# A change to a kernel

A Trainium2 kernel in Tile. Each change is traced through the code before it is run; then its result is given, and at the end why.

## The inputs

The reference program's inputs, by name, type and shape:

~~~text
x: float32 [6250, 128]
src: int32 [106250]
dst: int32 [106250]
edge_weight: float32 [106250]
L0_gnn_W1l: float32 [128, 128]
L0_gnn_b1l: float32 [128]
L0_gnn_W1r: float32 [128, 128]
L0_gnn_W2l: float32 [128, 128]
L0_gnn_b2l: float32 [128]
L0_gnn_W2r: float32 [128, 128]
L1_gnn_W_conv: float32 [128, 64]
L1_gnn_b_conv: float32 [64]
L1_gnn_W_lin: float32 [64, 128]
L1_gnn_b_lin: float32 [128]
L2_gnn_W1: float32 [128, 128]
L2_gnn_b1: float32 [128]
L2_gnn_W2: float32 [128, 128]
L2_gnn_b2: float32 [128]
L3_gnn_batch_ptr: int32 [11]
L3_gnn_W: float32 [3, 4, 128, 128]
L3_gnn_bias: float32 [3, 128]
L3_gnn_gamma: float32 [3, 128]
L3_gnn_beta: float32 [3, 128]
~~~

## The kernel

This version passes the check below. Parts that the changes do not touch are left out, as marked.

~~~python
from contextlib import ExitStack
import concourse.bass as bass
import concourse.tile as tile
from concourse import mybir
from concourse._compat import with_exitstack
from concourse.bass import ds
from concourse.masks import make_identity
F32 = mybir.dt.float32
BF16 = mybir.dt.bfloat16
FR = mybir.dt.float32r
U8 = mybir.dt.uint8
F16 = mybir.dt.float16
# ... lines 13 to 20 left out
P = 128
N = 6250
E = 106250
D = 128
DH = 64
NW = -(-N // P)
# ... lines 27 to 30 left out
J = 48
CW = 512
WPC = CW // P
RUNS = [(6, 4), (3, 3), (4, 4)]
SHAPE = [n for count, n in RUNS for _ in range(count)]
START = [sum(SHAPE[:c]) for c in range(len(SHAPE))]
NC = len(SHAPE)
KD = 17
# ... lines 39 to 41 left out
NEAR = 3
ND = 9
GW = range(START[ND], NW)
NG = len(GW)
PAIRS = [slice(w, min(w + 2, NW)) for w in GW[::2]]
KX = 2
KG = KD + KX
G_ROOM = P + KX * P // KD
RPP = -(-(ROWS + P + KX * P // KD + 1) // P)
L = RPP * KD
SLOTS, LOADS, STEP, HOTS, GROUP = 30, 12, 2, 5, 4
GROUPS = -(-KG // HOTS)
F_KEY, F_DST = 0, KD + 2 * J
F_CELL, F_LOW, F_W = F_DST + KD, F_DST + 2 * KD, F_DST + 3 * KD
# ... lines 56 to 66 left out
BASE = [START[c] * P * NW * P for c in range(NC)] + [NW * P * NW * P]
# ... lines 68 to 76 left out
def load_weights(nc, a, const, work, ps, ident, tags):
# ... lines 78 to 84 left out
    def transposed(name, ap):
        raw = work.tile([P, P], F32, name="raw", tag=tags[0])
        nc.scalar.dma_start(raw[:], ap)
        pt = ps.tile([P, P], F32, name="pt", tag=tags[1])
# ... lines 89 to 115 left out
def kernel_body(ctx: ExitStack, tc: tile.TileContext, a: dict, out: bass.AP):
    nc = tc.nc
    top = ctx.enter_context(tc.tile_pool(name="top", bufs=1))
    dram = ctx.enter_context(tc.tile_pool(name="dram", bufs=1, space=DRAM))
    ident = top.tile([P, P], F32, name="ident")
# ... lines 121 to 143 left out
    with tc.tile_pool(name="setup", bufs=1) as setup, \
            tc.tile_pool(name="ps_setup", bufs=2, space=PSUM) as ps:
# ... lines 146 to 190 left out
        dst = setup.tile([P, L + 2 * J], F32, name="dst")
# ... lines 192 to 206 left out
        nc.vector.tensor_reduce(dmin[:], by_row(dst[:, main]), AX.X, ALU.min)
        nc.vector.tensor_reduce(dmax[:], by_row(dst[:, main]), AX.X, ALU.max)
# ... lines 209 to 223 left out
        clow = setup.tile([P, NG], F32, name="clow")
        nc.gpsimd.iota(clow[:], pattern=[[P, NG]], base=GW[0] * P, channel_multiplier=0,
                       allow_small_or_imprecise_dtypes=True)
        ctop = setup.tile([P, NG], F32, name="ctop")
# ... lines 228 to 232 left out
        nc.vector.tensor_scalar(wor[:], row[:], -1.0, float(P * RPP + 1), op0=ALU.mult, op1=ALU.add)
        def rows(t):
            return t[:].unsqueeze(1).to_broadcast([P, NG, RPP])
        def regions(t):
            return t[:].unsqueeze(2).to_broadcast([P, NG, RPP])
        meets = setup.tile([P, NG, RPP], F32, name="meets")
        m2 = setup.tile([P, NG, RPP], F32, name="m2")
        ends = setup.tile([P, 2 * NG + 1], F32, name="ends")
# ... lines 241 to 244 left out
        nc.vector.tensor_reduce(ends[:, :NG], m2[:], AX.X, ALU.max)
        nc.vector.tensor_mul(m2[:], meets[:], rows(row))
        nc.vector.tensor_reduce(ends[:, NG:2 * NG], m2[:], AX.X, ALU.max)
        nc.vector.tensor_reduce(ends[:, 2 * NG:], odd[:, 0:5], AX.X, ALU.max)
        n = 2 * NG + 1
        et = ps.tile([P, P], F32, name="et")
        nc.tensor.transpose(et[:n, :], ends[:], ident[:])
# ... lines 252 to 254 left out
        nc.tensor.matmul(eb[:, :n], most[:].to_broadcast([n, P]), ident[:n, :n], start=True, stop=True)
        nc.vector.tensor_scalar(first[:], eb[:, :NG], -1.0, float(P * RPP), op0=ALU.mult, op1=ALU.add)
        nc.vector.tensor_scalar_min(first[:], first[:], float(ROWS))
        span = setup.tile([P, NG], F32, name="span")
        nc.vector.tensor_sub(span[:], eb[:, NG:2 * NG], first[:])
        nc.vector.tensor_scalar(span[:], span[:], float(G_ROOM), None, op0=ALU.is_gt)
        nc.vector.tensor_reduce(odd[:, 5:6], span[:], AX.X, ALU.max)
        nc.vector.tensor_tensor(odd[:, 5:6], odd[:, 5:6], eb[:, 2 * NG:n], op=ALU.max)
# ... lines 263 to 265 left out
    with tc.If(go == 1) as fork:
        usual_way(tc, a, out, dram, ident, part, first, keys, recs, edges, counts, weights, fills, empty)
    with fork.Else():
        general_way(tc, a, out, dram, ident, part)
@with_exitstack
def usual_way(ctx, tc, a, out, dram, ident, part, first, keys, recs, edges, counts, weights, fills, empty):
    nc = tc.nc
    const = ctx.enter_context(tc.tile_pool(name="const", bufs=1))
    tabs = ctx.enter_context(tc.tile_pool(name="tabs", bufs=1))
    work = ctx.enter_context(tc.tile_pool(name="work", bufs=2))
    ps_acc = ctx.enter_context(tc.tile_pool(name="ps_acc", bufs=2, space=PSUM))
    ps = ctx.enter_context(tc.tile_pool(name="ps", bufs=4, space=PSUM))
    ident8 = const.tile([P, P], U8, name="ident8")
    nc.vector.tensor_copy(ident8[:], ident[:])
# ... lines 280 to 282 left out
    eps = const.tile([P, 1], F32, name="eps")
    nc.vector.memset(eps[:], LN_EPS)
# ... lines 285 to 291 left out
    nc.vector.tensor_add(stacked[:], ident[:, :DH], ident[:, DH:])
    wt = load_weights(nc, a, early, work, ps, ident, ("y", "pp"))
    def new(name, n, d=D):
        return work.tile([P, n, d], F32, name=name, tag=name)
    def table(name, room, dt=F32):
        return tabs.tile([P, NW, D], dt, name=name, tag=f"room{room}")
    STEPS = 7
    def columns_room(tag):
        room = tabs.tile([P, NW // STEPS, STEPS * CW], U8, name="slots", tag=tag)
        while True:
            for i in range(NW // STEPS):
                yield room[:, i]
    def split(hi, lo, x):
        nc.scalar.copy(hi, x)
        nc.vector.tensor_sub(lo, x, hi.bitcast(F32))
    def bank():
        return ps.tile([P, CW], F32, name="pp", tag="pp")
    def turned(x, d=D):
        n = x.shape[1]
        pt = bank()
        for j in range(n):
            nc.tensor.transpose(pt[:d, j * P:(j + 1) * P], x[:, j, :], ident[:])
        t = work.tile([P, CW], F32, name="xT", tag="xT")
        nc.scalar.copy(t[:d, :n * P], pt[:d, :n * P])
        return t[:d]
    def times(n, xt, w, d=D):
        pm = bank()
        for j in range(n):
            nc.tensor.matmul(pm[:, j * d:(j + 1) * d], xt[:, j * P:(j + 1) * P], w, start=True, stop=True)
# ... lines 321 to 323 left out
    def per_feature(b, n):
        return b[:].unsqueeze(1).to_broadcast([P, n, b.shape[1]])
    def norm(dst, y):
        n = y.shape[1]
        st = work.tile([P, WPC, 6], F32, name="st")
        mv = work.tile([P, WPC, 2], F32, name="mv")
        for j in range(n):
            nc.vector.bn_stats(st[:, j, :], y[:, j, :])
            nc.vector.bn_aggr(mv[:, j, :], st[:, j, :])
        rs = work.tile([P, WPC], F32, name="rs")
        nc.scalar.activation(rs[:, :n], mv[:, :n, 1], AF.Sqrt, bias=eps[:, 0:1])
        nc.vector.reciprocal(rs[:, :n], rs[:, :n])
        for j in range(n):
            nc.vector.tensor_scalar(dst[:, j, :], y[:, j, :], mv[:, j, 0:1], rs[:, j:j + 1],
                                    op0=ALU.subtract, op1=ALU.mult)
    def columns(t, c, mat, dt, step, s0):
        cw, s1 = width(c), min(s0 + step, NW)
# ... lines 341 to 348 left out
    def accumulator():
        return ps_acc.tile([P, CW], F32, name="acc")
    def counted_sum(pool, c, parts, turns, own=False, wide_bufs=3, slots=None, since=0, until=NW, also=None):
        cw, acc, todo, t = width(c), accumulator(), [], None
        step = STEPS
        for s in range(since, until):
            r = (s - since) % step
            if r == 0:
                t = next(slots) if slots is not None else pool.tile([P, step * CW], U8, name="cols", tag="cols")
                t = columns(t, c, counts, U8, min(step, until - s), s)
                if own:
                    for j, w in enumerate(windows_of(c)):
                        if s <= w < min(s + step, until):
                            loop = t[:, (w - s) * cw + j * P:(w - s) * cw + (j + 1) * P]
                            nc.vector.tensor_tensor(loop, loop, ident8[:], op=ALU.add)
            if not todo:
                n, engine = turns[0]
                turns.append(turns.pop(0))
                wide = pool.tile([P, n * CW], FR, name=f"wide{engine}", tag=f"wide{engine}", bufs=wide_bufs)
                n = min(n, step - r, until - s)
                copy = nc.vector.tensor_copy if engine == "v" else nc.scalar.copy
                copy(wide[:, :n * cw], t[:, r * cw:(r + n) * cw])
                todo = [wide[:, i * cw:(i + 1) * cw] for i in range(n)]
            cols = todo.pop(0)
            for into, of_block, begin, end in [(acc, parts, since, until)] + ([also] if also else []):
# ... lines 374 to 379 left out
        return acc
    def sums_room():
        return work.tile([P, CW], F32, name="agg", tag="agg")
    def evicted(acc, cw, more=None):
        if more is not None:
            nc.vector.tensor_add(more[:, :cw], acc[:, :cw], more[:, :cw])
            return more
        t = sums_room()
        nc.scalar.copy(t[:, :cw], acc[:, :cw])
        return t
    scattered = {}
    kept = ctx.enter_context(tc.tile_pool(name="kept", bufs=1))
# ... lines 392 to 401 left out
    def both(hi, lo):
        return lambda s: [hi[:, s, :], lo[:, s, :]]
    KNOWN, AHEAD = START[ND], 8
    halves = {c: dram.tile([P, width(c)], F32, name=f"half{c}") for c in range(1, NC)}
    early_parts = {c: dram.tile([P, width(c)], F32, name=f"early{c}") for c in range(AHEAD)}
# ... lines 407 to 409 left out
    def fetched_sums(part):
        t = sums_room()
        nc.scalar.dma_start(t[:, :part.shape[1]], part[:])
        return t
    def mean_conv(c, acc, wl, more=None):
        n, ws = of(c)
        po = times(n, evicted(acc, width(c), more), wl)
        y = new("y", n)
        nc.vector.tensor_tensor(y[:], po, per_node(invdeg, ws, D), op=ALU.mult)
        return y
    def plus_product(y, x, w, bias):
        n = y.shape[1]
        nc.vector.tensor_add(y[:], y[:], times(n, turned(x), w))
        nc.vector.tensor_add(y[:], y[:], per_feature(bias, n))
# ... lines 424 to 428 left out
    def scatter(mat, dt, vals, i):
# ... lines 430 to 432 left out
        for k in range(KD):
            ins = nc.gpsimd.indirect_dma_start(
                out=mat[:], out_offset=bass.IndirectOffsetOnAxis(ap=celli[:, i, k:k + 1], axis=0),
                in_=vals[:, i, k:k + 1], in_offset=None,
                bounds_check=mat.shape[0] - 1, oob_is_err=False).ins
# ... lines 438 to 443 left out
            mine.append(in_line(ins))
            yield ins
        queue.append(mine[-1])
    class Paced:
        PRODUCTS, GROUP, FIRST = 3.4, 8, 80
# ... lines 449 to 456 left out
        def product(self, ins, n):
            self.products += n
            if self.todo and self.products >= self.begun * self.PRODUCTS:
                self.begun += self.GROUP
                self.some(self.GROUP, ins)
# ... lines 462 to 465 left out
    t0hi, t0lo, t1lo = table("t00", 0, FR), table("t01", 1, FR), table("t11", 3, FR)
    x = table("x", 2)
    load_nodes(nc.scalar, x, slice(0, NW))
    with tc.tile_pool(name="counted", bufs=2) as counted, tc.tile_pool(name="cells", bufs=1) as cells, \
            tc.tile_pool(name="hots", bufs=2) as hots, \
            tc.tile_pool(name="ps_half", bufs=1, space=PSUM) as ps_half, \
            tc.tile_pool(name="ps_deg", bufs=1, space=PSUM) as ps_deg:
# ... lines 473 to 484 left out
        def cell(i, m):
            c0, c1 = chunks_near(i)[0], chunks_near(i)[-1]
            dst, source = m[:, F_DST:F_DST + KD], m[:, F_CELL:F_CELL + KD]
            mine = m[:, F_KEY + J:F_KEY + J + KD].unsqueeze(2).to_broadcast([P, KD, J])
            same = hots.tile([P, KD, J], BF16, name="same", bufs=1)
            before = hots.tile([P, KD, J], BF16, name="before", bufs=1)
            f1 = work.tile([P, KD], F32, name="f1")
            f2 = work.tile([P, KD], F32, name="f2")
            f3 = work.tile([P, KD], F32, name="f3")
            low = work.tile([P, KD], I32, name="low")
# ... lines 495 to 501 left out
            nc.vector.tensor_reduce(f1[:], same[:], AX.X, ALU.add)
            nc.vector.tensor_scalar_add(cval[:, i, :], f1[:], 1.0)
            nc.vector.scalar_tensor_tensor(f2[:], source, float(width(c0)), dst, op0=ALU.mult, op1=ALU.add)
            nc.vector.tensor_sub(f2[:], f2[:], m[:, F_LOW:F_LOW + KD])
            nc.vector.tensor_scalar_add(f2[:], f2[:], float(BASE[c0] - START[c0] * P))
            if c0 < c1:
                turn, step = START[c1] * P, BASE[c1] - BASE[c0] - (START[c1] - START[c0]) * P
                f4 = work.tile([P, KD], F32, name="f4")
                if width(c0) == width(c1):
                    nc.vector.tensor_scalar(f4[:], dst, float(turn), float(step), op0=ALU.is_ge, op1=ALU.mult)
                else:
                    f5 = work.tile([P, KD], F32, name="f5")
                    nc.vector.tensor_scalar(f5[:], source, float(width(c1) - width(c0)), float(step),
                                            op0=ALU.mult, op1=ALU.add)
                    nc.vector.scalar_tensor_tensor(f4[:], dst, float(turn), f5[:], op0=ALU.is_ge, op1=ALU.mult)
                nc.vector.tensor_add(f2[:], f2[:], f4[:])
            if (i + 1) * P > ROWS:
                nc.vector.scalar_tensor_tensor(f3[:], dst, float(NOWHERE), f3[:], op0=ALU.is_ge, op1=ALU.add)
            nc.vector.scalar_tensor_tensor(celli[:, i, :], f3[:], FAR, f2[:], op0=ALU.mult, op1=ALU.max)
            nc.vector.tensor_copy(low[:], m[:, F_LOW:F_LOW + KD])
            nc.vector.tensor_tensor(celli[:, i, :], celli[:, i, :], low[:], op=ALU.bitwise_or)
            nc.vector.tensor_scalar_add(dloc[:], dst, -float(near(i)[0] * P))
            if i in dense:
                ew = hots.tile([P, KD, J], F32, name="ew", bufs=1)
                nc.vector.tensor_tensor(ew[:], same[:], beside(m[:, F_W + 1:F_W + 1 + KD]), op=ALU.mult)
                nc.vector.tensor_reduce(f1[:], ew[:], AX.X, ALU.add)
# ... lines 528 to 536 left out
        def degrees(i):
            acc = ps_deg.tile([4, NEAR * P], F32, name="pd")
            dloc, lw = degs.pop(i)
            for k in range(KD):
                oh = hots.tile([P, NEAR * P], BF16, name="oh", bufs=8)
                nc.vector.tensor_scalar(oh[:], iota[:], dloc[:, k:k + 1], None, op0=ALU.is_equal)
                nc.tensor.matmul(acc[:], lw[:, k, :], oh[:], start=k == 0, stop=k == KD - 1)
            t = cells.tile([4, NEAR * P], F32, name="degT")
            nc.scalar.copy(t[:], acc[:])
            pt = bank()
            for j in range(NEAR):
                nc.tensor.transpose(pt[:, 4 * j:4 * j + 4], t[:, j * P:(j + 1) * P], ident[:4, :4])
            here = sums_deg[:, near(i)[0]:near(i)[-1] + 1, :]
            nc.vector.tensor_add(here, here, pt[:, :4 * NEAR].rearrange("p (n d) -> p n d", d=4))
        def norms(c):
            n, ws = of(c)
            g = sums_deg[:, ws, :]
            h = work.tile([P, WPC], F32, name="degh")
            h2 = work.tile([P, WPC], F32, name="degh2")
            nc.vector.tensor_scalar_max(h[:, :n], g[:, :, 3], 1.0)
            nc.vector.reciprocal(invdeg[:, ws], h[:, :n])
            nc.vector.tensor_scalar_add(h[:, :n], g[:, :, 3], 1.0)
            nc.scalar.activation(h[:, :n], h[:, :n], AF.Sqrt)
            nc.vector.reciprocal(dinv[:, ws], h[:, :n])
# ... lines 561 to 563 left out
            nc.scalar.activation(h[:, :n], h[:, :n], AF.Sqrt)
            nc.vector.reciprocal(h[:, :n], h[:, :n])
            nc.vector.scalar_tensor_tensor(dinvw[:, ws], h2[:, :n], 0.0, h[:, :n], op0=ALU.is_gt, op1=ALU.mult)
# ... lines 567 to 569 left out
        def fetch_chunk(c):
            fetched.update((i, fetch(i)) for i in fresh(c, seen))
            seen.update(fetched)
        def count_cells(c):
            for i in fresh(c, counted_blocks):
                cell(i, fetched.pop(i))
                for _ in scatter(counts, U8, cval, i):
                    pass
                counted_blocks.add(i)
# ... lines 579 to 586 left out
        t1hi = table("t10", 2, FR)
# ... lines 588 to 590 left out
        for c in range(NC):
# ... lines 592 to 600 left out
            if c > 0:
                also = ps_half.tile([P, CW], F32, name="half"), both(t1hi, t1lo), 0, START[c]
            acc = counted_sum(counted, c, both(t0hi, t0lo), [(2, "s")], slots=slots, also=also)
            if c > 0:
                nc.scalar.dma_start(halves[c][:], evicted(also[0], width(c))[:, :width(c)])
            x = new("h", n)
            nc.vector.tensor_add(x[:], t0hi[:, ws].bitcast(F32), t0lo[:, ws].bitcast(F32))
            y = mean_conv(c, acc, wt["w1l"][:])
            plus_product(y, x[:], wt["w1r"][:], wt["b1l"])
# ... lines 610 to 612 left out
            plus_product(x, h[:], wt["w2r"][:], wt["b2l"])
            nc.scalar.dma_start(bases[c][:], x[:])
            for e in range(2 * (c - ND + 1), 2 * (c - ND + 2)):
                if 0 <= e < AHEAD:
                    half = fetched_sums(halves[e]) if e > 0 else None
                    acc = counted_sum(counted, e, both(t1hi, t1lo), [(2, "s")], slots=slots,
                                      since=START[e], until=KNOWN)
                    nc.scalar.dma_start(early_parts[e][:], evicted(acc, width(e), half)[:, :width(e)])
# ... lines 621 to 624 left out
    gsrc = kept.tile([P, NG, KG], I32, name="gsrc")
    gdst = kept.tile([P, NG, KG], F32, name="gdst")
    gwgt = kept.tile([P, NG, KG], F32, name="gwgt")
    at = kept.tile([P, NG, 1 + KX], I32, name="gat")
    for i, w in enumerate(GW):
        begin = first[:, i:i + 1]
        nc.vector.tensor_scalar_add(at[:, i, 0:1], begin, part[:, 0:1])
        more = work.tile([P, 1], F32, name="more")
        nc.vector.tensor_scalar(more[:], begin, float(P), float(KD), op0=ALU.add, op1=ALU.mult)
        for j in range(KX):
            nc.vector.tensor_scalar(at[:, i, 1 + j:2 + j], more[:], part[:, 0:1], float(j * P),
                                    op0=ALU.add, op1=ALU.add)
    def gathered_edges(i, behind):
        m = kept.tile([P, NR], F32, name="gm", bufs=2)
        e = kept.tile([P, KX, 3], F32, name="ge", bufs=2)
        for t, table_of, j in [(m[:], recs, 0)] + [(e[:, j, :], edges, 1 + j) for j in range(KX)]:
            queue.append(in_line(nc.gpsimd.indirect_dma_start(
# ... lines 642 to 644 left out
        for ins in (nc.vector.tensor_scalar_add(gdst[:, i, :KD], m[:, R_DST:R_DST + KD], low),
                    nc.vector.tensor_copy(gsrc[:, i, :KD], m[:, R_CELL:R_CELL + KD]),
                    nc.vector.tensor_copy(gwgt[:, i, :KD], m[:, R_W:R_W + KD]),
                    nc.vector.tensor_scalar_add(gdst[:, i, KD:], e[:, :, 0], low),
                    nc.vector.tensor_copy(gsrc[:, i, KD:], e[:, :, 1]),
                    nc.vector.tensor_copy(gwgt[:, i, KD:], e[:, :, 2])):
            tc.add_manual_dep(ins.ins, behind.name, ORDER, reason="nothing waits for a fetch")
    wt |= load_hop_weights(nc, a, ctx.enter_context(tc.tile_pool(name="const2", bufs=1)))
    nc.vector.tensor_copy(wt["wk"][:, 12], ident[:])
    turns = [(2, "v"), (2, "s"), (2, "v"), (1, "s")]
    xr = tabs.tile([P, NW, D], F32, name="xr", tag="xr")
    with tc.tile_pool(name="counted2", bufs=2) as counted:
        t2 = table("t2", 0, FR)
        slots = columns_room("room1")
        for c in range(NC):
            n, ws = of(c)
            nc.scalar.dma_start(xr[:, ws], bases[c][:])
            half = fetched_sums(early_parts[c] if c < AHEAD else halves[c])
            acc = counted_sum(counted, c, both(t1hi, t1lo), turns, slots=slots,
                              since=KNOWN if c < AHEAD else START[c])
            y = mean_conv(c, acc, wt["w2l"][:], half)
            nc.vector.tensor_add(y[:], y[:], xr[:, ws])
            norm(xr[:, ws], y)
            pm = times(n, turned(xr[:, ws]), wt["wconv"][:], DH)
            u = new("u", n, DH)
            nc.vector.tensor_tensor(u[:], pm, per_node(dinv, ws, DH), op=ALU.mult)
            split(t2[:, ws, :DH], t2[:, ws, DH:], u[:])
        def sym_conv(c, sums, bias, d=D):
            n, ws = of(c)
            r = new("y", n, d)
            nc.vector.tensor_tensor(r[:], sums, per_node(dinv, ws, d), op=ALU.mult)
            nc.vector.tensor_add(r[:], r[:], per_feature(bias, n))
            return r
        def next_parts(c, hi, lo, x):
            n, ws = of(c)
            u = new("u", n)
            nc.vector.tensor_tensor(u[:], x, per_node(dinv, ws, D), op=ALU.mult)
            split(hi[:, ws], lo[:, ws], u[:])
        def summed(c, parts, w):
            return times(SHAPE[c], evicted(counted_sum(counted, c, parts, turns, own=True), width(c)), w)
        t3 = table("t30", 2, FR), table("t31", 3, FR)
        for c in range(NC):
            n, ws = of(c)
            agg = evicted(counted_sum(counted, c, lambda s: [t2[:, s, :]], turns, own=True,
                                      slots=slots), width(c))
            pr = bank()
            for j in range(n):
                nc.tensor.matmul(pr[:, j * DH:(j + 1) * DH], agg[:, j * P:(j + 1) * P], stacked[:],
                                 start=True, stop=True)
            r = sym_conv(c, pr[:, :n * DH].rearrange("p (n d) -> p n d", d=DH), wt["bconv"], DH)
            nc.vector.tensor_scalar_max(r[:], r[:], 0.0)
            po = times(n, turned(r, DH), wt["wlin"][:])
            y = new("h", n)
            nc.vector.tensor_tensor(y[:], po, per_feature(wt["blin"], n), op=ALU.add)
            nc.vector.tensor_add(y[:], y[:], xr[:, ws])
            norm(xr[:, ws], y)
            next_parts(c, *t3, xr[:, ws])
        t4 = table("t40", 0, FR), table("t41", 1, FR)
        for c in range(NC):
            n, ws = of(c)
            r = sym_conv(c, summed(c, both(*t3), wt["g1"][:]), wt["gb1"])
            nc.vector.tensor_scalar_max(r[:], r[:], 0.0)
            next_parts(c, *t4, r[:])
        hop_out, hid = table("hop", 2), table("hid", 3)
        residual = dram.tile([P, NW, D], F32, name="residual")
        stored = [dram.tile([P * NW, D], F32, name=f"stored{i}") for i in range(2)]
        def store(ws, i, t):
            nc.scalar.dma_start(stored[i].rearrange("(p w) d -> p w d", p=P)[:, ws, :], t[:, ws])
        paced.rest()
        LATE = NC - -(-NG // 2)
        for c in range(NC):
            n, ws = of(c)
            r = sym_conv(c, summed(c, both(*t4), wt["g2"][:]), wt["gb2"])
            nc.vector.tensor_add(r[:], r[:], xr[:, ws])
            norm(xr[:, ws], r)
            nc.scalar.dma_start(residual[:, ws, :], xr[:, ws])
            po = times(n, turned(xr[:, ws]), wt["wk"][:, 0])
            nc.vector.tensor_tensor(hid[:, ws], xr[:, ws], per_feature(wt["bias0"], n), op=ALU.add)
            nc.vector.tensor_add(hid[:, ws], hid[:, ws], po)
            last = nc.vector.tensor_tensor(hop_out[:, ws], xr[:, ws], per_node(dinvw, ws, D), op=ALU.mult)
            store(ws, 0, hop_out)
            for i in range(2 * (c - LATE), 2 * (c - LATE) + 2):
                if 0 <= i < NG:
                    gathered_edges(i, last.ins)
    early_pool.__exit__(None, None, None)
    ohs = ctx.enter_context(tc.tile_pool(name="ohs", bufs=3))
# ... lines 731 to 755 stand in the diff
                pm, m = bank(), min(2, n - b)
# ... lines 757 to 808 stand in the diff
            idle = False
            while not idle:
                while self.begun and self.begun[0][0] is None:
                    self.begun.pop(0)
                while self.ends and len(self.begun) < 2:
                    self.begun.append([self.ends.pop(0), self.clock])
                idle = True
                for one in self.begun:
                    if one[0] and one[1] <= self.clock:
                        spent, wait = next(one[0], (0.0, None))
                        self.clock += spent
# ... lines 820 to 830 stand in the diff
                    in_offset=bass.IndirectOffsetOnAxis(ap=gsrc[:, i, k:k + 1], axis=0))
                self.pool += self.PACE
                self.lands.append(self.pool + self.LAND)
                self.asked += 1
        def slot(self, g):
            return (self.h * NG * KG + g) % SLOTS
        def hot(self, g):
            i, q = divmod(g % (NG * GROUPS), GROUPS)
            ks = slice(q * HOTS, min((q + 1) * HOTS, KG))
            m = ks.stop - ks.start
            oh = ohs.tile([P, HOTS, P], FR, name="oh")
# ... lines 842 to 880 stand in the diff
                self.turn()
                self.clock += 0.1
        def hop(self, h):
            for c in range(ND):
                cw, acc, t = width(c), accumulator(), None
                for s in range(NW):
                    self.wait(lambda: (h - 1, s) in self.when)
                    if s % STEP == 0:
                        t = columns(weighed[self.loads % 2][:, self.loads // 2 % (LOADS // 2), :], c, weights, F32, STEP, s)
                        self.loads += 1
                    nc.tensor.matmul(acc[:, :cw], tables[h][:, s, :], t[:, s % STEP * cw:(s % STEP + 1) * cw],
                                     start=s == 0, stop=s == NW - 1)
                    self.clock += self.DENSE * cw / CW
                    self.turn()
# ... lines 895 to 901 stand in the diff
        stream.wait(lambda: stream.h == 9 and not stream.ends and not any(one[0] for one in stream.begun))
def edge_rows(ap):
    return ap[J:J + P * G_RPP * K].rearrange("(p r k) -> p r k", p=P, k=K)
@with_exitstack
def general_way(ctx, tc, a, out, top_dram, ident, part):
    nc = tc.nc
    const = ctx.enter_context(tc.tile_pool(name="g_const", bufs=1))
    msgs = ctx.enter_context(tc.tile_pool(name="g_msgs", bufs=16))
    hots = ctx.enter_context(tc.tile_pool(name="g_hots", bufs=8))
    work = ctx.enter_context(tc.tile_pool(name="g_work", bufs=3))
    loop = ctx.enter_context(tc.tile_pool(name="g_loop", bufs=2))
    ps_sum = ctx.enter_context(tc.tile_pool(name="g_ps_sum", bufs=2, space=PSUM))
    ps_deg = ctx.enter_context(tc.tile_pool(name="g_ps_deg", bufs=1, space=PSUM))
    ps_t = ctx.enter_context(tc.tile_pool(name="g_ps_t", bufs=2, space=PSUM))
    ps_mm = ctx.enter_context(tc.tile_pool(name="g_ps_mm", bufs=2, space=PSUM))
    dram = ctx.enter_context(tc.tile_pool(name="g_dram", bufs=2, space=DRAM))
    iota = const.tile([P, P], F32, name="iota")
    nc.gpsimd.iota(iota[:], pattern=[[1, P]], base=0, channel_multiplier=0,
                   allow_small_or_imprecise_dtypes=True)
    wlow = const.tile([P, NW], F32, name="wlow")
    nc.gpsimd.iota(wlow[:], pattern=[[P, NW]], base=0, channel_multiplier=0,
                   allow_small_or_imprecise_dtypes=True)
    eps = const.tile([P, 1], F32, name="eps")
    nc.vector.memset(eps[:], LN_EPS)
    first = const.tile([P, NW], F32, name="first")
    npass = const.tile([P, 1], I32, name="npass")
    recs = dram.tile([P * G_RPP, G_NF * K], F32, name="g_recs", bufs=1)
    with tc.tile_pool(name="g_setup", bufs=1) as setup:
        src_sb = setup.tile([P, G_RPP, K], I32, name="src_sb")
        dst_sb = setup.tile([P, G_RPP, K], I32, name="dst_sb")
        rec = setup.tile([P, G_RPP, G_NF, K], F32, name="rec")
        nc.sync.dma_start(dst_sb[:], edge_rows(a["dst"]))
        nc.scalar.dma_start(src_sb[:], edge_rows(a["src"]))
        nc.sync.dma_start(rec[:, :, 2, :], edge_rows(a["edge_weight"]))
        nc.vector.tensor_copy(rec[:, :, 1, :], dst_sb[:])
        nc.scalar.copy(rec[:, :, 0, :], src_sb[:])
        nc.vector.memset(rec[:, :, 3, :], 1.0)
        nc.sync.dma_start(recs.rearrange("(p r) c -> p (r c)", p=P),
                          rec.rearrange("p r f k -> p (r f k)"))
        dmin = setup.tile([P, G_RPP], F32, name="dmin")
        dmax = setup.tile([P, G_RPP], F32, name="dmax")
        nc.vector.tensor_reduce(dmin[:], rec[:, :, 1, :], AX.X, ALU.min)
        nc.vector.tensor_reduce(dmax[:], rec[:, :, 1, :], AX.X, ALU.max)
        wtop = setup.tile([P, NW], F32, name="wtop")
        nc.vector.tensor_scalar_add(wtop[:], wlow[:], float(P))
        row = setup.tile([P, G_RPP], F32, name="row")
        nc.gpsimd.iota(row[:], pattern=[[1, G_RPP]], base=1, channel_multiplier=G_RPP,
                       allow_small_or_imprecise_dtypes=True)
        wor = setup.tile([P, G_RPP], F32, name="wor")
        nc.vector.tensor_scalar(wor[:], row[:], -1.0, float(P * G_RPP + 1), op0=ALU.mult, op1=ALU.add)
# ... lines 952 to 965 left out
        et = ps_t.tile([P, P], F32, name="pt")
        nc.tensor.transpose(et[:2 * NW, :], ends[:], ident[:])
# ... lines 968 to 970 left out
        nc.tensor.matmul(eb[:, :2 * NW], top[:].to_broadcast([2 * NW, P]), ident[:2 * NW, :2 * NW],
                         start=True, stop=True)
        nc.vector.tensor_scalar(first[:], eb[:, :NW], -1.0, float(P * G_RPP), op0=ALU.mult, op1=ALU.add)
# ... lines 974 to 979 left out
        nc.vector.tensor_scalar(mosti[:], most[:], 1.0, float(P - 1), op0=ALU.max, op1=ALU.add)
# ... lines 981 to 986 left out
    wt = load_weights(nc, a, const, work, ps_t, ident, ("m0", "pt"))
    wt |= load_hop_weights(nc, a, const)
    wk = wt["wk"]
    xr = const.tile([P, NW, D], F32, name="xr")
    hid = const.tile([P, NW, D], F32, name="hid")
# ... lines 992 to 999 left out
    def chunks(pt, pd, table, d, src, dl, rec, weighted, begun):
        for k in range(K):
# ... lines 1002 to 1005 left out
            oh = hots.tile([P, P], F32, name="oh")
            if weighted:
                nc.vector.tensor_scalar(oh[:], iota[:], dl[:, k:k + 1], rec[:, 2, k:k + 1],
                                        op0=ALU.is_equal, op1=ALU.mult)
            else:
                nc.vector.tensor_scalar(oh[:], iota[:], dl[:, k:k + 1], None, op0=ALU.is_equal)
            s, e = k == 0 and not begun, k == K - 1
            nc.tensor.matmul(pt, oh[:], m[:], start=s, stop=e)
            if pd is not None:
                nc.tensor.matmul(pd, oh[:], rec[:, 2:4, k], start=s, stop=e)
    def edge_sum(table, d, after, weighted=False, degrees=False):
# ... lines 1017 to 1021 left out
        with tc.For_i(0, passes):
            nc.vector.tensor_scalar(rows[:], rows[:], float(P), float(G_ROWS), op0=ALU.add, op1=ALU.min)
            with tc.For_i(0, NW) as w:
# ... lines 1025 to 1035 left out
                nc.vector.tensor_scalar(dl[:], rec[:, 1, :], low[:, 0:1], None, op0=ALU.subtract)
                pt = ps_sum.tile([P, D], F32, name="ps")
                pd = ps_deg.tile([P, 2], F32, name="pd") if degrees else None
                chunks(pt[:, :d], pd[:] if degrees else None, table, d, src, dl, rec, weighted, False)
                here = more[:, ds(w, 1), :d].rearrange("p o d -> p (o d)")
                nc.vector.tensor_add(here, here, pt[:, :d])
# ... lines 1042 to 1046 left out
    def turned(x, d=D):
        pt = ps_t.tile([P, P], F32, name="pt")
        nc.tensor.transpose(pt[:d, :], x, ident[:])
        t = work.tile([P, P], F32, name="xT", bufs=4)
        nc.scalar.copy(t[:d, :], pt[:d, :])
        return t[:d, :]
    def times(*pairs, d=D):
        pm = ps_mm.tile([P, D], F32, name="pm")
        for i, (xt, w) in enumerate(pairs):
            nc.tensor.matmul(pm[:, :d], xt, w, start=i == 0, stop=i == len(pairs) - 1)
        return pm[:, :d]
    def scaled(dst, x, col):
        nc.scalar.activation(dst, x, AF.Copy, scale=col)
    def inv_sqrt(dst, x, bias=0.0):
        root = work.tile([P, 1], F32, name="root")
        nc.scalar.activation(root[:], x, AF.Sqrt, bias=bias)
        nc.vector.reciprocal(dst, root[:])
    def norm(dst, y):
        st = work.tile([P, 6], F32, name="st")
        nc.vector.bn_stats(st[:], y)
        mv = work.tile([P, 2], F32, name="mv")
        nc.vector.bn_aggr(mv[:], st[:])
        rs = work.tile([P, 1], F32, name="rs")
        inv_sqrt(rs[:], mv[:, 1:2], eps[:, 0:1])
        nc.vector.tensor_scalar(dst, y, mv[:, 0:1], rs[:, 0:1], op0=ALU.subtract, op1=ALU.mult)
    def table(d=D):
        return dram.tile([NW * P, d], F32, name=f"table{d}")
    def store(t, w, x):
        nc.sync.dma_start(t[w * P:(w + 1) * P, :], x)
    def new(name, d=D):
        return work.tile([P, d], F32, name=name)
    def mean_conv(w, sums, wl, wr, bias, x):
        m = new("m0")
        scaled(m[:], sums, invdeg[:, w:w + 1])
        po = times((turned(m[:]), wl[:]), (turned(x), wr[:]))
        y = new("y0")
        nc.vector.tensor_add(y[:], po, bias[:])
        return y
    def after_0a(w, sums, degs):
# ... lines 1086 to 1088 left out
        nc.vector.reciprocal(invdeg[:, one], cnt[:, 0:1])
# ... lines 1090 to 1096 left out
        y = mean_conv(w, sums, wt["w1l"], wt["w1r"], wt["b1l"], xr[:, w])
        nc.vector.tensor_scalar_max(hid[:, w], y[:], 0.0)
        store(t0, w, hid[:, w])
    def after_0b(w, sums, _):
        y = mean_conv(w, sums, wt["w2l"], wt["w2r"], wt["b2l"], hid[:, w])
        nc.vector.tensor_add(y[:], y[:], xr[:, w])
        norm(xr[:, w], y[:])
        scaled(hid[:, w, :DH], times((turned(xr[:, w]), wt["wconv"][:]), d=DH), dinv[:, w:w + 1])
        store(t1, w, hid[:, w, :DH])
    def sym_conv(w, sums, bias, d=D):
        s = new("s1", d)
        nc.vector.tensor_add(s[:], sums, hid[:, w, :d])
        r = new("r1", d)
        nc.vector.scalar_tensor_tensor(r[:], s[:], dinv[:, w:w + 1], bias[:], op0=ALU.mult, op1=ALU.add)
        return r
    def after_1(w, sums, _):
        r = sym_conv(w, sums, wt["bconv"], DH)
        nc.vector.tensor_scalar_max(r[:], r[:], 0.0)
        po = times((turned(r[:], DH), wt["wlin"][:]))
        y = new("y1")
        nc.vector.tensor_add(y[:], po, wt["blin"][:])
        nc.vector.tensor_add(y[:], y[:], xr[:, w])
        norm(xr[:, w], y[:])
        scaled(hid[:, w], times((turned(xr[:, w]), wt["g1"][:])), dinv[:, w:w + 1])
        store(t2, w, hid[:, w])
    def after_2a(w, sums, _):
        r = sym_conv(w, sums, wt["gb1"])
        nc.vector.tensor_scalar_max(r[:], r[:], 0.0)
        scaled(hid[:, w], times((turned(r[:]), wt["g2"][:])), dinv[:, w:w + 1])
        store(t3, w, hid[:, w])
    def layer_start(w, l, h):
        po = times((turned(h), wk[:, 4 * l]))
        nc.vector.tensor_add(hid[:, w], h, wt[f"bias{l}"][:])
        nc.vector.tensor_add(hid[:, w], hid[:, w], po)
        u = new("u")
        scaled(u[:], h, dinvw[:, w:w + 1])
        store(hop_out, w, u[:])
    def after_2b(w, sums, _):
        r = sym_conv(w, sums, wt["gb2"])
        nc.vector.tensor_add(r[:], r[:], xr[:, w])
        norm(xr[:, w], r[:])
        layer_start(w, 0, xr[:, w])
    def after_3(l, k):
        def after(w, sums, _):
            xk = new("xk")
            scaled(xk[:], sums, dinvw[:, w:w + 1])
            po = times((turned(xk[:]), wk[:, 4 * l + k]))
            nc.vector.tensor_add(hid[:, w], hid[:, w], po)
            if k < 3:
                u = new("u")
                scaled(u[:], xk[:], dinvw[:, w:w + 1])
                store(hop_out, w, u[:])
                return
            h = new("h3")
            norm(h[:], hid[:, w])
            nc.vector.tensor_mul(h[:], h[:], wt[f"gamma{l}"][:])
            nc.vector.tensor_add(h[:], h[:], wt[f"beta{l}"][:])
# ... lines 1154 to 1159 left out
            norm(o[:], h[:])
# ... lines 1161 to 1179 left out
_INS = [
    "x", "src", "dst", "edge_weight",
# ... lines 1182 to 1186 left out
_FILL = {"src": 0, "dst": NOWHERE, "edge_weight": 0}
def kernel(**inputs):
    import concourse.bacc as bacc
    import numpy as np
    from concourse.bass_utils import run_bass_kernel_spmd
    nc = bacc.Bacc("TRN2", target_bir_lowering=False, num_devices=1)
    arrays, args = {}, {}
    for name in _INS:
# ... lines 1195 to 1198 left out
        args[name] = nc.dram_tensor(f"in_{name}", v.shape, mybir.dt.from_np(v.dtype), kind="ExternalInput").ap()
# ... lines 1200 to 1204 left out
~~~

## The check

Each version is built for the chip and then run in the instruction-level simulator with its race detector on. The run must end, and the outputs must be finite and agree with the reference within bounds. A version can fail by a data race, a semaphore race, a deadlock, NaN or inf, wrong values, a read of memory that it has not written, or a refusal by the build. The simulator fills memory that was never written with NaN and refuses most reads of bytes that still belong to an earlier tile. Tile gives a tile its slot at its first write; tiles of one tag take their slots in the order in which the code first writes them, while other ready work may be reordered; a deadlock over slots is found when the kernel is built.

## Change 1, to the kernel above

~~~diff
--- before.py
+++ after.py
@@ -731,25 +731,55 @@
     ps_g = ctx.enter_context(tc.tile_pool(name="ps_g", bufs=2, space=PSUM))
     fetched_rows = ohs.tile([P, SLOTS, D], F32, name="rows", bufs=1)
     weighed = [tabs.tile([P, LOADS // 2, STEP * CW], F32, name="weighed", tag=tag) for tag in ("room1", "xr")]
+    def turned_slowly(x, now):
+        n = x.shape[1]
+        pt = bank()
+        for j in range(n):
+            nc.tensor.transpose(pt[:, j * P:(j + 1) * P], x[:, j, :], ident[:])
+        yield n * now.TURN, 0.6
+        xt = work.tile([P, CW], F32, name="xT", tag="xT")
+        nc.scalar.copy(xt[:, :n * P], pt[:, :n * P])
+        yield 0.0, 1.2
+        return xt
+    def norm_slowly(dst, y, now):
+        n = y.shape[1]
+        st = work.tile([P, WPC, 6], F32, name="st")
+        mv = work.tile([P, WPC, 2], F32, name="mv")
+        for j in range(n):
+            nc.vector.bn_stats(st[:, j, :], y[:, j, :])
+            nc.vector.bn_aggr(mv[:, j, :], st[:, j, :])
+            yield 0.0, 0.7
+        rs = work.tile([P, WPC], F32, name="rs")
+        nc.scalar.activation(rs[:, :n], mv[:, :n, 1], AF.Sqrt, bias=eps[:, 0:1])
+        yield 0.0, 0.7
+        nc.vector.reciprocal(rs[:, :n], rs[:, :n])
+        for j in range(n):
+            nc.vector.tensor_scalar(dst[:, j, :], y[:, j, :], mv[:, j, 0:1], rs[:, j:j + 1],
+                                    op0=ALU.subtract, op1=ALU.mult)
+            yield 0.0, 0.6
     def hop_end(h, ws, acc, t, now, gathered):
         l, k = h // 3, h % 3 + 1
         n = ws.stop - ws.start
+        step = 0.4 + 0.2 * n
+        yield 0.0, 0.6
         y = new("y", n)
         if gathered:
             sums, part_sums = new("h", n), new("u", n)
             halves = acc[:, :n * 2 * D].rearrange("p (n d) -> p n d", d=2 * D)
             nc.scalar.copy(part_sums[:], halves[:, :, :D])
+            yield 0.0, 0.8
             nc.vector.tensor_add(sums[:], part_sums[:], halves[:, :, D:])
+            yield 0.0, step
             if k < 3:
                 nc.vector.tensor_tensor(t[:, ws], sums[:], per_node(dinvw2, ws, D), op=ALU.mult)
+                now.done(h, ws, 1.5)
+                yield 0.0, step
                 store(ws, (h + 1) % 2, t)
-                now.done(h, ws, 5.0)
-            yield 0.0, 5.5
-            agg = turned(sums[:])
-            yield n * now.SMALL, 4.0
+            agg = yield from turned_slowly(sums, now)
         else:
-            agg = evicted(acc, n * P)
-            yield 0.0, 4.0
+            agg = sums_room()
+            nc.scalar.copy(agg[:, :n * P], acc[:, :n * P])
+            yield 0.0, 1.4
         if k < 3 and not gathered:
             i = 4 * l + k
             for b in range(0, n, 2):
@@ -757,52 +787,62 @@
                 for j in range(m):
                     nc.tensor.matmul(pm[:, j * 2 * D:(j + 1) * 2 * D], agg[:, (b + j) * P:(b + j + 1) * P],
                                      wt["wk"][:, i::12 - i, :], start=True, stop=True)
+                yield m * now.WIDE, 0.6
                 pm = pm[:, :m * 2 * D].rearrange("p (n d) -> p n d", d=2 * D)
                 bs = slice(ws.start + b, ws.start + b + m)
                 nc.vector.tensor_tensor(t[:, bs], pm[:, :, D:], per_node(dinvw2, bs, D), op=ALU.mult)
+                now.done(h, bs, 1.5)
                 nc.vector.tensor_tensor(y[:, b:b + m], pm[:, :, :D], per_node(dinvw, bs, D), op=ALU.mult)
+                yield 0.0, 1.2
             store(ws, (h + 1) % 2, t)
-            now.done(h, ws, 5.0 + n * now.WIDE)
             nc.vector.tensor_add(hid[:, ws], hid[:, ws], y[:])
-            yield n * now.WIDE, 0.0
             return
         po = times(n, agg, wt["wk"][:, 4 * l + k])
+        yield n * now.SMALL, 0.6
         nc.vector.tensor_tensor(y[:], po, per_node(dinvw, ws, D), op=ALU.mult)
+        yield 0.0, step
         nc.vector.tensor_add(hid[:, ws], hid[:, ws], y[:])
         if k < 3:
-            yield n * now.SMALL, 0.0
             return
-        x = ohs.tile([P, n, D], F32, name="x", bufs=2)
-        norm(x, hid[:, ws])
-        nc.vector.tensor_tensor(x[:], x[:], per_feature(wt[f"gamma{l}"], n), op=ALU.mult)
-        nc.vector.tensor_tensor(x[:], x[:], per_feature(wt[f"beta{l}"], n), op=ALU.add)
-        nc.vector.tensor_scalar_max(x[:], x[:], 0.0)
+        yield 0.0, step
         if h == 8:
             nc.scalar.dma_start(y[:], residual[:, ws, :])
+        x = ohs.tile([P, n, D], F32, name="x", bufs=2)
+        yield from norm_slowly(x, hid[:, ws], now)
+        nc.vector.tensor_tensor(x[:], x[:], per_feature(wt[f"gamma{l}"], n), op=ALU.mult)
+        yield 0.0, step
+        nc.vector.tensor_tensor(x[:], x[:], per_feature(wt[f"beta{l}"], n), op=ALU.add)
+        yield 0.0, step
+        nc.vector.tensor_scalar_max(x[:], x[:], 0.0)
+        yield 0.0, step
+        if h == 8:
             nc.vector.tensor_add(x[:], x[:], y[:])
+            yield 0.0, step
             o = new("u", n)
-            norm(o, x)
+            yield from norm_slowly(o, x, now)
             for j, w in enumerate(range(ws.start, ws.stop)):
                 rows = P if w < NW - 1 else LAST
                 nc.scalar.dma_start(out[w * P:w * P + rows, :], o[:rows, j, :])
             return
         nc.vector.tensor_tensor(t[:, ws], x[:], per_node(dinvw, ws, D), op=ALU.mult)
+        now.done(h, ws, 1.5)
+        yield 0.0, step
         store(ws, (h + 1) % 2, t)
-        now.done(h, ws, 11.0)
-        yield n * now.SMALL, 10.0
-        xt = turned(x[:])
-        yield n * now.SMALL, 5.0
+        xt = yield from turned_slowly(x, now)
         po = times(n, xt, wt["wk"][:, 4 * (l + 1)])
+        yield n * now.SMALL, 0.6
         nc.vector.tensor_tensor(hid[:, ws], x[:], per_feature(wt[f"bias{l + 1}"], n), op=ALU.add)
+        yield 0.0, step
         nc.vector.tensor_add(hid[:, ws], hid[:, ws], po)
-        yield n * now.SMALL, 0.0
     class Stream:
-        DENSE, GATHERED, SMALL, WIDE, PACE, LAND, AHEAD = 0.86, 0.12, 0.29, 0.45, 1.26, 7.0, SLOTS - 4
+        DENSE, GATHERED, TURN, SMALL, WIDE = 0.86, 0.13, 0.1, 0.25, 0.45
+        PACE, LAND, READY, AHEAD = 1.26, 4.5, 2.5, SLOTS - 2
         def __init__(self):
             self.clock = self.pool = 0.0
             self.ends, self.begun = [], []
             self.when = {(-1, w): 0.0 for w in range(NW)}
-            self.h, self.asked, self.taken, self.loads, self.lands = 0, 0, 0, 0, []
+            self.h, self.asked, self.prepared, self.taken, self.loads = 0, 0, 0, 0, 0
+            self.lands, self.ready = [], []
         def done(self, h, ws, lag):
             self.when.update({(h, w): self.clock + lag for w in range(ws.start, ws.stop)})
         def work(self):
@@ -820,11 +860,11 @@
                         one[:] = (one[0], self.clock + wait) if wait is not None else (None, 0.0)
                         idle = False
         def ask(self):
-            while self.asked < NG * KG and self.asked < self.taken + self.AHEAD:
+            while self.asked < NG * KG and self.asked < self.prepared + self.AHEAD:
                 if self.asked == 0:
                     if any((self.h - 1, w) not in self.when for w in range(NW)):
                         return
-                    self.pool = max(self.pool, 4.0 + max(self.when[self.h - 1, w] for w in range(NW)))
+                    self.pool = max(self.pool, 5.0 + max(self.when[self.h - 1, w] for w in range(NW)))
                 i, k = divmod(self.asked, KG)
                 nc.gpsimd.indirect_dma_start(
                     out=fetched_rows[:, self.slot(self.asked), :], out_offset=None, in_=stored[self.h % 2][:],
@@ -842,39 +882,43 @@
             nc.vector.tensor_tensor(oh[:, :m, :], iota[:, :P].unsqueeze(1).to_broadcast([P, m, P]),
                                     gdst[:, i, ks].unsqueeze(2).to_broadcast([P, m, P]), op=ALU.is_equal)
             return oh
+        def prepare(self):
+            i, k = divmod(self.prepared, KG)
+            if k % HOTS == 0:
+                g = (self.h * NG + i) * GROUPS + k // HOTS
+                self.oh = self.oh_next if g else self.hot(0)
+                self.oh_next = self.hot(g + 1) if g + 1 < 9 * NG * GROUPS else None
+            x = fetched_rows[:, self.slot(self.prepared), :]
+            w = gwgt[:, i, k:k + 1]
+            if self.prepared % GROUP == 0:
+                self.both = ohs.tile([P, GROUP, 2 * D], FR, name="both", bufs=4)
+            both = self.both[:, self.prepared % GROUP, :]
+            nc.scalar.activation(both[:, :D], x, AF.Copy, scale=w)
+            nc.vector.scalar_tensor_tensor(both[:, D:], x, w, both[:, :D].bitcast(F32),
+                                           op0=ALU.mult, op1=ALU.subtract)
+            self.ready.append((max(self.lands.pop(0), self.clock) + self.READY, self.oh[:, k % HOTS, :], both))
+            self.prepared += 1
         def take(self):
             i, k = divmod(self.taken, KG)
             if k == 0 and i % 2 == 0:
                 self.acc = ps_g.tile([P, CW], F32, name="gacc")
-            if k % HOTS == 0:
-                g = (self.h * NG + i) * GROUPS + k // HOTS
-                self.oh = self.oh_next if g else self.hot(0)
-                self.oh_next = self.hot(g + 1) if g + 1 < 9 * NG * GROUPS else None
-            x = fetched_rows[:, self.slot(self.taken), :]
-            w = gwgt[:, i, k:k + 1]
-            if self.taken % GROUP == 0:
-                self.both = ohs.tile([P, GROUP, 2 * D], FR, name="both", bufs=4)
-            both = self.both[:, self.taken % GROUP, :]
-            nc.scalar.activation(both[:, :D], x, AF.Copy, scale=w)
-            nc.vector.scalar_tensor_tensor(both[:, D:], x, w, both[:, :D].bitcast(F32),
-                                           op0=ALU.mult, op1=ALU.subtract)
+            _, oh, both = self.ready.pop(0)
             j = i % 2
-            nc.tensor.matmul(self.acc[:, j * 2 * D:(j + 1) * 2 * D], self.oh[:, k % HOTS, :], both,
-                             start=k == 0, stop=k == KG - 1)
-            self.lands.pop(0)
+            nc.tensor.matmul(self.acc[:, j * 2 * D:(j + 1) * 2 * D], oh, both, start=k == 0, stop=k == KG - 1)
             self.taken += 1
             self.clock += self.GATHERED
             if k == KG - 1 and GW[i] == PAIRS[i // 2].stop - 1:
                 self.ends.append(hop_end(self.h, PAIRS[i // 2], self.acc, tables[self.h + 1], self, True))
             if self.taken == NG * KG:
-                self.h, self.asked, self.taken = self.h + 1, 0, 0
+                self.h, self.asked, self.prepared, self.taken = self.h + 1, 0, 0, 0
         def turn(self):
             if self.h < 9:
                 self.ask()
             while self.lands and self.lands[0] <= self.clock:
+                self.prepare()
+                self.ask()
+            while self.ready and self.ready[0][0] <= self.clock:
                 self.take()
-                if self.h < 9:
-                    self.ask()
             self.work()
         def wait(self, ready):
             while not ready():
@@ -895,7 +939,7 @@
                 self.ends.append(hop_end(h, of(c)[1], acc, tables[h + 1], self, False))
     tables = {0: hop_out}
     stream = Stream()
-    with tc.manual_schedule(engines={mybir.EngineType.PE}):
+    with tc.manual_schedule(engines={mybir.EngineType.PE, mybir.EngineType.Activation, mybir.EngineType.DVE}):
         for h in range(9):
             tables[h + 1] = table("hop", 2 - 2 * ((h + 1) % 2))
             stream.hop(h)
~~~

### Trace

1. Hunks, in diff order.
   - `turned_slowly` (tags "pp", "xT") and `norm_slowly` (tags "st", "mv", "rs") become generators.
   - The gathered part of `hop_end` gains yields, and `now.done(h, ws, 1.5)` now stands before `store(ws, (h + 1) % 2, t)`.
   - The dense part calls `now.done(h, bs, 1.5)` per pair of windows, inside the loop and before the store.
   - The layer end (k == 3) is cut by yields; `now.done` there also precedes the store.
   - `Stream` gets new constants, with AHEAD = SLOTS - 2 = 28, and the fields `prepared` and `ready`.
   - `ask` is bounded by `prepared`.
   - `take` is split into `prepare` (tags "oh", "both") and `take` (PE only, `gacc`).
   - `turn` calls ask, prepare, take and work.
   - `manual_schedule` now names PE, Activation and DVE.

2. Sizes. NW = 49 and SHAPE is six 4s, three 3s, four 4s, so START[9] = 33 and NG = 16. KG = 19, so a hop has 304 gathers. GROUPS = 4, with hot groups of 5, 5, 5 and 4.

3. Question: can two live hop ends exhaust a tag under fixed order? `len(self.begun) < 2` allows at most two. Each holds one "y", one "h", one "x", one "xT", one "agg", and one each of "st", "mv" and "rs", against two slots each. "u" holds `part_sums`, last read before `o` is first written, so it is one per end. "pp" holds one bank per end against four. A third end begins only after an earlier one has issued all its instructions, so every release stands earlier in the code. This closes.

4. Question: can `prepare` outrun `take` on "both" (4 tiles of 4)? Landings are spaced PACE = 1.26 and a take follows 2.5 later, so about two or three are pending, plus those of one turn. A block needs 13 or more pending. A turn spends 0.86 on a dense product, plus hop-end products (0.9 for a WIDE pair, 0.5 for a SMALL of two), so 13 is far off. Also 304 % 4 = 0, so no group straddles hops.

5. Tag "oh" has 3 slots. At the first `prepare` of group g, `hot(g + 1)` takes the slot of group g-2. It needs the last take of g-2 already issued, while five landings (about 6.3) have passed since that item landed, when g-1 has four. A 2.5 lag plus two turns below roughly 1.9 each fits. A crowded turn of about 2.9 would have to repeat back to back to break it. Even then PE would still hold products whose operands are ready. Nothing certain is found here.

6. `fetched_rows` slots: `asked < prepared + 28`, so item g is asked only after item g-30 was prepared, and both readers of the slot (the ACT copy and the DVE product) stand earlier in the code. The offset per hop is 304 % 30 = 4, and `slot` uses the running `self.h * NG * KG + g`. At a hop change `prepared` is reset only when all 304 are taken, and `lands` is empty by then. This closes.

7. Operands: `norm_slowly` indexes `dst[:, j, :]` on tiles or on `hid[:, ws]`; `turned_slowly` writes at most four 128-column blocks of one 512-column bank; `scalar_tensor_tensor` takes its operands from SBUF. The gathered sum reads PSUM through one operand only, since `part_sums` is copied first. That matters because the Trainium skill's PSUM page says a VectorE instruction given two PSUM tensor inputs reads the second as zeros. It holds.

8. Now the order of `done` and `store`. Question: what does `when` guard? The dense hop reads `tables[h]`, written just before `done`, so program order is right for it. But `ask` also tests `any((self.h - 1, w) not in self.when ...)` and then issues gathers from `stored[self.h % 2][:]`. The bytes there come from `store`, not from the table write.

9. Hop 0 by hand. Ends of h = 0 store to `stored[1]`. The take of gather 303 appends the end of windows 47 and 48 and sets `self.h` = 1, `asked` = 0. Suppose that end brings the last missing `when`. It runs: `nc.vector.tensor_tensor(t[:, ws], ...)`, then `now.done(h, ws, 1.5)`, then `yield 0.0, step` with step = 0.8, and only on its next resume `store`. All 49 entries (0, w) now exist.

10. The next `turn` begins with `self.ask()`, before `self.work()`. `done` sets the time 1.5 ahead, but the test in `ask` is membership, not time; that number only moves `self.pool`. So `ask` issues gathers 0 to 27 of hop 1 at once, reading `stored[1]`, and the store of windows 47 and 48 is traced after them.

11. Could the store still come first? Only if, in the same `work()` call, the other live end spends 0.8 or more of clock. With the waits between its yields this would have to coincide. In `wait` the step is 0.1 per turn and `ask` still precedes `work`, so the gathers come first.

12. If a dense end is last instead: for chunk 8, n = 3, the trip b = 2 calls `now.done(h, bs, 1.5)`, writes `y`, yields (0.0, 1.2), and stores after the loop. The same gap opens, with all three windows of chunk 8 unstored. So whichever end is last, a yield lies between its `done` and its `store`. Hop 1 onwards repeats it.

13. Does a dependency repair the order? Dependencies follow program order: the gather comes first, so the later store waits for the gather as a write after a read. That gives an ordered pair, so no race, and no cycle: the gathers need only slots already read. Yet the gather sees what stood there before.

14. What stood there? In hop 1, `stored[1]` has had no earlier writer: before the hops only `store(ws, 0, hop_out)` runs, on index 0. The rows of the missing windows were never written, so they hold NaN. Gathers 0 to 27 fetch 28 * 128 = 3584 rows by `gsrc`, whose sources may lie in any window; with sources spread over the graph some fall in the missing ones. NaN times `gwgt` goes into `both`, then into `gacc`. A one-hot product spreads NaN over the whole column of the sum, since 0 times NaN is NaN. From h = 2 on the stale rows would be finite values of an earlier hop.

15. Weighing. Pools, PSUM use, slots and operands close. The early `done` is met at the first hop change and survives almost every interleaving. The first sign is NaN through the gathered sums; a refusal as an unwritten read is the near alternative, and stale finite values the next. The forecast is a failure with NaN.

Verdict before the run: it produces NaN or inf (chance of passing: 8 in 100).

### Result

The version produced NaN or inf.

~~~text
NonfiniteError: stored1_19058 has 1408 nan elements, 8.59375% of the runs that the gather moves
~~~

## Trying a fix

Steps 8 to 14 found this fault. The message confirms it: `stored1` is hop 1's source, and 1408 of one gather's 128 * 128 elements, 8.59375%, are eleven unwritten rows. A repair must make `ask` wait for stores, leaving `done` early for the dense products.

~~~diff
--- before.py
+++ after.py
@@ -776,4 +776,5 @@
                 yield 0.0, step
                 store(ws, (h + 1) % 2, t)
+                now.saved(h, ws, 1.5)
             agg = yield from turned_slowly(sums, now)
         else:
@@ -796,4 +797,5 @@
                 yield 0.0, 1.2
             store(ws, (h + 1) % 2, t)
+            now.saved(h, ws, 1.5)
             nc.vector.tensor_add(hid[:, ws], hid[:, ws], y[:])
             return
@@ -829,4 +831,5 @@
         yield 0.0, step
         store(ws, (h + 1) % 2, t)
+        now.saved(h, ws, 1.5)
         xt = yield from turned_slowly(x, now)
         po = times(n, xt, wt["wk"][:, 4 * (l + 1)])
@@ -842,6 +845,9 @@
             self.ends, self.begun = [], []
             self.when = {(-1, w): 0.0 for w in range(NW)}
+            self.kept = dict(self.when)
             self.h, self.asked, self.prepared, self.taken, self.loads = 0, 0, 0, 0, 0
             self.lands, self.ready = [], []
+        def saved(self, h, ws, lag):
+            self.kept.update({(h, w): self.clock + lag for w in range(ws.start, ws.stop)})
         def done(self, h, ws, lag):
             self.when.update({(h, w): self.clock + lag for w in range(ws.start, ws.stop)})
@@ -863,7 +869,7 @@
             while self.asked < NG * KG and self.asked < self.prepared + self.AHEAD:
                 if self.asked == 0:
-                    if any((self.h - 1, w) not in self.when for w in range(NW)):
+                    if any((self.h - 1, w) not in self.kept for w in range(NW)):
                         return
-                    self.pool = max(self.pool, 5.0 + max(self.when[self.h - 1, w] for w in range(NW)))
+                    self.pool = max(self.pool, 5.0 + max(self.kept[self.h - 1, w] for w in range(NW)))
                 i, k = divmod(self.asked, KG)
                 nc.gpsimd.indirect_dma_start(
~~~

All three kinds of hop end now enter `kept` only after their store is issued, so every gather of hops 1 to 8 follows all 49 windows' stores. `turn` still calls `work`, so no end waits on a gather that it holds back. The new time only shifts when gathers are asked. The remaining risk is a slot deadlock, above all over the three "oh" tiles; step 5's margin makes it less likely. Chance of passing: 77 in 100.

The patched version passed the check.

The run confirms that, with `ask` testing `kept`, the gathers read only written rows and no deadlock over "oh" shows; the patched version was not run on a chip. This cures the fault and keeps the early `done` for the dense products. Only gathers asked before a store are given up. "The new time only shifts when gathers are asked" is false: it moves `self.pool` and `lands`, which pace `prepare`. No hunk ran alone.

## Why change 1 failed

From the code: a gather must be traced after the stores whose rows it reads, because Tile takes the order of two accesses to the same bytes from the code. In the passing kernel given first, `store` stood before `now.done` with no yield between them, so membership in `when` covered both. A chip would be harmed too, by the code: in hop 1 the gathers read unwritten DRAM, and at later hop changes rows from two hops before.

The trace in hindsight. The forecast was right, and by the real cause. Steps 8 to 10 decided it. Two steps are false. One is step 15, "The first sign is NaN through the gathered sums"; the message reports NaN at the gather's own read of its source, before any product. The other is step 7: `norm_slowly` never takes `hid[:, ws]` as `dst`; one call passes it as `y`, and `dst` is always the tile `x` or `o`. Nothing rests on it. The recounted numbers hold: 28 asks, 3584 rows, 304 gathers, a step of 0.8. Steps 4 and 5 rested on clock estimates; the patched version keeps the class constants of `Stream` and the `prepare`/`take` split, and it passed, so no deadlock over "both" or "oh" was met. No second fault showed. NaN spreading into `gacc` was not shown by a run.

To carry over. When straight-line code becomes a generator with yields, check for each flag which instructions it stands for: code that asks for gathers from a DRAM copy must not see its flag before the store of that copy is issued; that the on-chip table is written is not enough.
